# A change to a kernel

A Trainium2 kernel in raw Bass. Each change is traced through the code before it is run; then its result is given, and at the end why.

## The inputs

From the reference program:

~~~python
kernel_name = 'mk_flamingo_gated_d1_seqx_r8_5c7a4e'
~~~

The reference program's inputs, by name, type and shape:

~~~text
x: float32 [4, 256, 256]
ctx_512: float32 [4, 256, 64]
g_xattn: float32 [1]
g_ffn: float32 [1]
L0_xattn_Wq: float32 [64, 64]
L0_xattn_Wk: float32 [64, 64]
L0_xattn_gamma_raw: float32 []
L0_ffn_gate_w: float32 [8, 256]
L0_ffn_w_gate: float32 [8, 256, 176]
L0_ffn_w_up: float32 [8, 256, 176]
L0_ffn_w_down: float32 [8, 176, 256]
L0_ffn_sw_gate: float32 [256, 704]
L0_ffn_sw_up: float32 [256, 704]
L0_ffn_sw_down: float32 [704, 256]
L0_ffn_shared_gate_w: float32 [256, 1]
~~~

## The kernel

This version passes the check below. Parts that the changes do not touch are left out, as marked.

~~~python
from contextlib import ExitStack
import concourse.bass as bass
from concourse import mybir
ALU = mybir.AluOpType
ACT = mybir.ActivationFunctionType
F32 = mybir.dt.float32
F32R = mybir.dt.float32r
U32 = mybir.dt.uint32
P = 128
NB, NTOK, D, DC = 4, 256, 256, 64
KD = D // P
E, EI, SI = 8, 176, 704
MOE_CH = E * EI // P
CHUNKS = (E * EI + SI) // P
SH_CH = CHUNKS - MOE_CH
TAIL = E * EI + SI - CHUNKS * P
PAIRS = CHUNKS // 2
SLOTS = PAIRS + 1
TOPK = int(NTOK * 0.3)
ROUNDS = (TOPK + 7) // 8
EPS = 1e-5
CW = 10
TOPK_DONE = [1, 2, 4, 6, 8, ROUNDS]
C_SLOT = SH_CH // 2
C_SLOTS = PAIRS - C_SLOT
BIG = 3.0e38
assert 2 * PAIRS == CHUNKS and TAIL == 64 and NTOK == 2 * P
PIECE = 1024
PIECES = []
# ... lines 30 to 32 left out
C_IOTA, C_HALF, C_SCAL, C_GW = P, P + 8, P + 9, P + 12
CONST = C_GW + KD * CW
WCOLS = PIECE * (len(PIECES) - 1) + 512
RING = 5
EARLY = 7
WARM_LOAD, WARM_COPY, WARM_TOPK, WARM_Y = 7, 3, 7, 12
def gu_at(chunk):
    n = PIECES.index(("tail", CHUNKS) if chunk == CHUNKS else ("gu", chunk - chunk % 2))
    return n, n * PIECE + (0 if chunk == CHUNKS else 512 * (chunk % 2))
def wd_at(chunk):
    n = PIECES.index(("tail", CHUNKS) if chunk == CHUNKS else ("wd", chunk - chunk % 4))
    return n, n * PIECE + (256 if chunk == CHUNKS else 256 * (chunk % 4))
def is_expert(chunk):
    return SH_CH <= chunk < CHUNKS
def build(nc, x, qk_in, const, wpack, out):
    x_v = x.rearrange("b (r p) d -> p (b r) d", p=P)
    out_v = out.rearrange("b (r p) d -> p (b r) d", p=P)
    NSLOT = NB * SLOTS
    with ExitStack() as ctx:
        def sb(name, shape, dt=F32):
            return ctx.enter_context(nc.sbuf_tensor(name, shape, dt))
        def sem(name):
            return ctx.enter_context(nc.semaphore(name))
        def bank(name):
            return ctx.enter_context(nc.psum_tensor(name, [P, 512], F32))
        gate_ps = [bank("gate0"), bank("gate1")]
        up_ps = [bank("up0"), bank("up1")]
        sim_ps = bank("sim_ps")
        down_ps = [bank("down0"), bank("down1")]
        misc_ps = bank("misc")
        c_ps = sim_ps
        xs = sb("xs", [P, 2 * NB, D])
        qk_sb = sb("qk_sb", [DC, 2 * DC + NB * NTOK])
        w_qk = qk_sb[:, 0:2 * DC]
        ctxT = qk_sb[:, 2 * DC:]
        qT = sb("qT", [DC, NB * NTOK])
        kT = sb("kT", [DC, NB * NTOK])
# ... lines 70 to 77 left out
        coef = sb("coef", [P, 4])
        c_res, c_adj, c_ffn = coef[:, 1:2], coef[:, 2:3], tscal[:, 1:2]
        gw = sb("gw", [P, KD, 2 * CW], F32R)
        shared_w = sb("shared_w", [P, NB, 2])
        raw = sb("raw", [P, RING, PIECE])
        w_hi = sb("w_hi", [P, WCOLS], F32R)
        w_lo = sb("w_lo", [P, WCOLS], F32R)
        sim = sb("sim", [P, NB, 2, NTOK])
        work = sb("work", [P, 2, NTOK])
        top8 = sb("top8", [P, 2, 8])
        th1 = sb("th1", [P, 2, NTOK])
        adj = sb("adj", [P, 2, NTOK])
        st1 = sb("st1", [P, 2, 6])
        mv1 = sb("mv1", [P, NB, 2, 2])
# ... lines 92 to 108 left out
        c_sb = sb("c_sb", [P, 2, NTOK])
        act_in = sb("act_in", [P, 1])
        act_out = sb("act_out", [P, 1])
        silu_sb = sb("silu_sb", [P, 2, 512])
        h32 = sb("h32", [P, 2, 512])
        h_hi = sb("h_hi", [P, 3, 512], F32R)
        h_lo = sb("h_lo", [P, 3, 512], F32R)
        qk0_in, ctx_in, const_in = (sem(n) for n in ("qk0_in", "ctx_in", "const_in"))
        c_in = sem("c_in")
# ... lines 118 to 120 left out
        qk_ready, sim_ready, adjT_ready, yT_ready, logit_ready, cT_ready = (sem(n) for n in (
            "qk_ready", "sim_ready", "adjT_ready", "yT_ready", "logit_ready", "cT_ready"))
        gu_ready, down_done = sem("gu_ready"), sem("down_done")
        tscal_done, q_copied, sim_copied, tanh_done, th1_done, base_done = (sem(n) for n in (
            "tscal_done", "q_copied", "sim_copied", "tanh_done", "th1_done", "base_done"))
        yhi_done, tdz_done, cT_copied, silu_done, hhi_done, whi_done = (sem(n) for n in (
            "yhi_done", "tdz_done", "cT_copied", "silu_done", "hhi_done", "whi_done"))
        zeroed, xstat_step, mv1_done, topk_step, adj_done, x2a_done, x2_done = (sem(n) for n in (
            "zeroed", "xstat_step", "mv1_done", "topk_step", "adj_done", "x2a_done", "x2_done"))
        stat2_step, mv2_done, y_done, ylo_done, route_step, dz_done, comb_done = (sem(n) for n in (
            "stat2_step", "mv2_done", "y_done", "ylo_done", "route_step", "dz_done", "comb_done"))
        t2_done, hid_done, moe_added, out_done, k_copied, shared_done = (sem(n) for n in (
            "t2_done", "hid_done", "moe_added", "out_done", "k_copied", "shared_done"))
        lg_copied, tail_lo_done = sem("lg_copied"), sem("tail_lo_done")
        gw_split, coef_step, ln1_step, ln1_done = (sem(n) for n in (
            "gw_split", "coef_step", "ln1_step", "ln1_done"))
        rs2_step, rs2_done, wlo_done, hlo_done = (sem(n) for n in (
            "rs2_step", "rs2_done", "wlo_done", "hlo_done"))
        def later_sim_bank(b):
            return {1: sim_ps, 2: down_ps[0], 3: up_ps[1]}[b]
        def sim_bank(b, r):
            if b == 0:
                return (misc_ps, down_ps[1])[r][:, 0:NTOK]
            return later_sim_bank(b)[:, r * NTOK:(r + 1) * NTOK]
        def batches_of_sim(b):
            return b + 2
        def yT_bank(b, k):
            return down_ps[0][:, 0:NTOK] if b == 0 and k == 1 else misc_ps[:, k * NTOK:(k + 1) * NTOK]
        def halves_of_y(b, k):
            return 1 + k if b == 0 else b + 2
        def qk_bank(b):
            return (up_ps[1], gate_ps[0], gate_ps[1], up_ps[0])[b]
        def hidden_made(eng, s):
            if C_SLOT <= s % SLOTS < PAIRS:
                eng.wait_ge(hid_done, s // SLOTS * C_SLOTS + s % SLOTS - C_SLOT + 1)
            else:
                eng.wait_ge(t2_done, s + 1)
        def low_made(eng, s):
            if s % SLOTS == PAIRS:
                eng.wait_ge(tail_lo_done, s // SLOTS + 1)
            else:
                eng.wait_ge(hlo_done, s // SLOTS * PAIRS + s % SLOTS + 1)
        block = ctx.enter_context(nc.Block())
        @block.sync
        def _(sp):
            def spread_c(b):
                sp.wait_ge(cT_copied, b + 1)
                if b >= 2:
                    sp.wait_ge(hid_done, C_SLOTS * (b - 1))
                sp.dma_start(c_sb[:, b % 2, :], cT[:, None, :].to_broadcast([E, P // E, NTOK])).then_inc(c_in, 16)
            first = 2 * DC + NTOK
            sp.dma_start(qk_sb[:, 0:first], qk_in[:, 0:first]).then_inc(qk0_in, 16)
            sp.dma_start(xs[:, 0:2, :], x_v[:, 0:2, :]).then_inc(x_in[0], 16)
            for n in range(len(PIECES)):
                if n == len(PIECES) - 1:
# ... lines 176 to 180 left out
                if n == 0:
                    sp.dma_start(qk_sb[:, first:], qk_in[:, first:]).then_inc(ctx_in, 16)
                if 1 <= n < NB:
                    b = n
                    sp.dma_start(xs[:, 2 * b:2 * b + 2, :], x_v[:, 2 * b:2 * b + 2, :]).then_inc(x_in[b], 16)
            for b in range(NB):
                if b + 1 < NB:
                    spread_c(b + 1)
                for i in (2 * b, 2 * b + 1):
                    sp.wait_ge(out_done, i + 1)
                    sp.dma_start(out_v[:, i, :], xs[:, i, :]).then_inc(out_sent, 16)
            sp.wait_ge(out_sent, 16 * 2 * NB)
        @block.tensor
        def _(pe):
            def query_key(b, ps):
                pe.matmul(ps[:, 0:NTOK], w_qk, ctxT[:, b * NTOK:(b + 1) * NTOK],
                          start=True, stop=True).then_inc(qk_ready, 1)
            def similarity(b):
                pe.wait_ge(q_copied, b + 1)
                pe.wait_ge(k_copied, b + 1)
                for r in range(2):
                    i = 2 * b + r
                    pe.matmul(sim_bank(b, r), qT[:, i * P:(i + 1) * P], kT[:, b * NTOK:(b + 1) * NTOK],
                              start=True, stop=True).then_inc(sim_ready, 1)
            def transpose_adj(b):
                for c in range(2):
                    pe.wait_ge(adj_done, 2 * b + c + 1)
                    for r in range(2):
                        last = pe.transpose(misc_ps[:, r * NTOK + c * P:r * NTOK + (c + 1) * P],
                                            adj[:, c, r * P:(r + 1) * P], ident)
                last.then_inc(adjT_ready, 1)
            def transpose_y(b):
                for r in range(2):
                    pe.wait_ge(y_done, 2 * b + r + 1)
                    for k in range(KD):
                        half = pe.transpose(yT_bank(b, k)[:, r * P:(r + 1) * P], y[:, r, k * P:(k + 1) * P], ident)
                        if r == 1:
                            half.then_inc(yT_ready, 1)
            def logits(b):
                pe.wait_ge(yhi_done, halves_of_y(b, 1))
                pe.wait_ge(ylo_done, halves_of_y(b, 1))
                pe.wait_ge(gw_split, 2)
                for r in range(2):
                    for k in range(KD):
                        at = slice(k * NTOK + r * P, k * NTOK + (r + 1) * P)
                        base = r * 2 * CW
                        pe.matmul(misc_ps[:, base:base + 2 * CW], yT_hi[:, b, at], gw[:, k, :],
                                  start=(k == 0), stop=False, skip_group_check=True)
                        last = pe.matmul(misc_ps[:, base:base + CW], yT_lo[:, b, at], gw[:, k, 0:CW],
                                         start=False, stop=(k == KD - 1), skip_group_check=True)
                last.then_inc(logit_ready, 1)
            def transpose_comb(b):
                pe.wait_ge(comb_done, b + 1)
                for r in range(2):
                    last = pe.transpose(misc_ps[0:E, r * P:(r + 1) * P], comb[:, r, :], ident)
                last.then_inc(cT_ready, 1)
            def gate_up(s, between=None):
                g, m = s // SLOTS, s % SLOTS
                if s >= 2:
                    pe.wait_ge(silu_done, s - 1)
                    pe.wait_ge(t2_done, s - 1)
                chunks = (2 * m, 2 * m + 1) if m < PAIRS else (CHUNKS,)
                for q, c in enumerate(chunks):
                    n, col = gu_at(c)
                    if g == 0:
                        pe.wait_ge(whi_done, n + 1)
                        pe.wait_ge(wlo_done, n + 1)
                    banks = (gate_ps, up_ps) if m < PAIRS else (gate_ps,)
                    for y_part, made, parts in ((yT_hi, yhi_done, (w_hi, w_lo)), (yT_lo, ylo_done, (w_hi,))):
                        for half, dst in enumerate(banks):
                            for k in range(KD):
                                if m == 0 and q == 0 and half == 0:
                                    pe.wait_ge(made, halves_of_y(g, k))
                                wk = slice(col + (half * KD + k) * P, col + (half * KD + k + 1) * P)
                                for w in parts:
                                    last = pe.matmul(dst[s % 2][:, q * NTOK:(q + 1) * NTOK], w[:, wk],
                                                     y_part[:, g, k * NTOK:(k + 1) * NTOK],
                                                     start=(y_part is yT_hi and k == 0 and w is w_hi),
                                                     stop=(y_part is yT_lo and k == KD - 1))
                    if q == 0 and between is not None:
                        between()
                last.then_inc(gu_ready, 1)
            def down(s):
                g, m = s // SLOTS, s % SLOTS
                pe.wait_ge(hhi_done, s + 1)
                if m == 0 and g >= 1:
                    pe.wait_ge(out_done, 2 * g)
                if m == C_SLOT and g >= 1:
                    pe.wait_ge(moe_added, g)
                chunks = (2 * m, 2 * m + 1)
                if g == 0:
                    piece = wd_at(chunks[-1] if m < PAIRS else CHUNKS)[0]
                    pe.wait_ge(whi_done, piece + 1)
                    pe.wait_ge(wlo_done, piece + 1)
                if m == PAIRS:
                    col = wd_at(CHUNKS)[1]
                    for n, (rows, w) in enumerate(((slice(P - TAIL, P), w_lo), (slice(0, P), w_hi))):
                        if n == 1:
                            low_made(pe, s)
                        for r in range(2):
                            last = pe.matmul(down_ps[1][:, r * D:(r + 1) * D], h_hi[rows, s % 3, r * P:(r + 1) * P],
                                             w[rows, col:col + D], start=False, stop=(n == 1), skip_group_check=True)
                    last.then_inc(down_done, 1)
                    return
                for h, parts in ((h_hi, (w_hi, w_lo)), (h_lo, (w_hi,))):
                    if h is h_lo:
                        low_made(pe, s)
                    for q, c in enumerate(chunks):
                        wc = slice(wd_at(c)[1], wd_at(c)[1] + D)
                        for r in range(2):
                            for w in parts:
                                last = pe.matmul(down_ps[0 if is_expert(c) else 1][:, r * D:(r + 1) * D],
                                                 h[:, s % 3, q * NTOK + r * P:q * NTOK + (r + 1) * P], w[:, wc],
                                                 start=(c in (0, SH_CH) and r == 0 and h is h_hi and w is w_hi),
                                                 stop=(c == CHUNKS - 1 and h is h_lo),
                                                 skip_group_check=True)
                last.then_inc(down_done, 1)
            def keep_warm(n):
                for _ in range(n):
                    pe.matmul(gate_ps[0][:, :], idle[:, 0:P], idle[:, :], start=True, stop=True)
# ... lines 301 to 311 left out
            pe.wait_ge(topk_step, 4 * (ROUNDS - 4))
            keep_warm(WARM_TOPK)
            pe.wait_ge(const_in, 16)
            transpose_adj(0)
            keep_warm(WARM_Y)
            pe.wait_ge(x2_done, 1)
            transpose_y(0)
            pe.wait_ge(sim_copied, batches_of_sim(NB - 1))
            for s in range(NSLOT):
                g, m = s // SLOTS, s % SLOTS
                gate_up(s, between={0: lambda: logits(g), 1: lambda: transpose_comb(g)}.get(m))
                if m == 8 and g + 1 < NB:
                    transpose_y(g + 1)
                if s >= 2:
                    down(s - 2)
                if m == 6 and g + 1 < NB:
                    pe.wait_ge(cT_copied, g + 1)
                    transpose_adj(g + 1)
# ... lines 330 to 332 left out
        def _(act):
            def weights_hi(n):
                w = min(PIECE, WCOLS - n * PIECE)
                act.wait_ge(raw_in[n % RING], 16 * (n // RING + 1))
                act.activation(w_hi[:, n * PIECE:n * PIECE + w], raw[:, n % RING, 0:w], ACT.Copy).then_inc(whi_done, 1)
            def copy_q(b):
                act.wait_ge(qk_ready, b + 1)
                act.activation(qT[:, b * NTOK:(b + 1) * NTOK], qk_bank(b)[0:DC, 0:NTOK], ACT.Copy).then_inc(q_copied, 1)
            def copy_k(b):
                act.activation(kT[:, b * NTOK:(b + 1) * NTOK], qk_bank(b)[DC:2 * DC, 0:NTOK], ACT.Copy).then_inc(k_copied, 1)
            def copy_sim(b):
                if b == 0:
                    for r in range(2):
                        act.wait_ge(topk_step, 3 + r)
                        act.activation(sim[:, 0, r, :], sim_bank(0, r), ACT.Copy).then_inc(sim_copied, 1)
                else:
                    act.wait_ge(sim_ready, 2 * b + 2)
                    act.activation(sim[:, b, :, :], later_sim_bank(b)[:, :], ACT.Copy).then_inc(sim_copied, 1)
            def tanh_sim(b):
                act.wait_ge(sim_copied, batches_of_sim(b))
                if b >= 1:
                    act.wait_ge(adj_done, 2 * b)
                act.activation(th1[:, :, :], sim[:, b, :, :], ACT.Tanh, scale=1.0 / 32).then_inc(tanh_done, 1)
                act.wait_ge(tanh_done, b + 1)
                act.activation(th1[:, :, :], th1[:, :, :], ACT.Copy, bias=1.0).then_inc(th1_done, 1)
            def residual_base(b):
                act.wait_ge(ln1_done, b + 1)
                for r in range(2):
                    act.activation(xs[:, 2 * b + r, :], xs[:, 2 * b + r, :], ACT.Identity,
                                   bias=ln1[:, b, 3, r:r + 1], scale=ln1[:, b, 2, r:r + 1]).then_inc(base_done, 1)
            def split_y(b):
                if b == 0:
                    for k in range(KD):
                        act.wait_ge(yT_ready, k + 1)
                        act.activation(yT_hi[:, 0, k * NTOK:(k + 1) * NTOK], yT_bank(0, k), ACT.Copy).then_inc(yhi_done, 1)
                else:
                    act.wait_ge(yT_ready, KD * (b + 1))
                    act.activation(yT_hi[:, b, :], misc_ps[:, :], ACT.Copy).then_inc(yhi_done, 1)
            def copy_cT(b):
                act.wait_ge(cT_ready, b + 1)
                if b >= 1:
                    act.wait_ge(c_in, 16 * b)
                act.activation(cT[:, :], misc_ps[0:E, 0:NTOK], ACT.Copy).then_inc(cT_copied, 1)
            def silu(s):
                act.wait_ge(gu_ready, s + 1)
                if s >= 2:
                    act.wait_ge(t2_done, s - 1)
                if s % SLOTS < PAIRS:
                    act.activation(silu_sb[:, s % 2, :], gate_ps[s % 2][:, :], ACT.Silu).then_inc(silu_done, 1)
                else:
                    act.activation(silu_sb[P - TAIL:P, s % 2, 0:NTOK], gate_ps[s % 2][0:TAIL, 0:NTOK],
                                   ACT.Silu).then_inc(silu_done, 1)
            def hidden_hi(s):
                hidden_made(act, s)
                if s >= 3:
                    act.wait_ge(down_done, s - 2)
                rows, cols = (slice(0, P), 512) if s % SLOTS < PAIRS else (slice(P - TAIL, P), NTOK)
                act.activation(h_hi[rows, s % 3, 0:cols], h32[rows, s % 2, 0:cols], ACT.Copy).then_inc(hhi_done, 1)
            act.wait_ge(zeroed, 2)
            act.activation(act_out[:, :], act_in[:, :], ACT.Silu)
            act.wait_ge(const_in, 16)
            act.activation(tscal[:, 0:2], scal_sb[:, 0:2], ACT.Tanh).then_inc(tscal_done, 1)
            act.activation(tscal[:, 2:3], scal_sb[:, 2:3], ACT.Tanh, scale=0.5).then_inc(tscal_done, 1)
            copy_q(0)
            weights_hi(0)
            copy_sim(0)
            tanh_sim(0)
            for n in range(1, EARLY):
                weights_hi(n)
                if n == 1:
                    for b in range(1, NB):
                        copy_q(b)
# ... lines 405 to 407 left out
                if 2 <= n <= NB:
                    copy_sim(n - 1)
            split_y(0)
            tanh_sim(1)
            for s in range(NSLOT):
                g, m = s // SLOTS, s % SLOTS
                if m == 0:
                    act.wait_ge(dz_done, g + 1)
                    act.activation(tdz[:, :, :], dz[:, :, :], ACT.Tanh, scale=0.5).then_inc(tdz_done, 1)
                if m == 1:
                    copy_cT(g)
                silu(s)
                if g == 0 and EARLY + m < len(PIECES):
                    weights_hi(EARLY + m)
                if m == 3 and g + 1 < NB:
                    residual_base(g + 1)
                if m == 8 and g + 1 < NB:
                    split_y(g + 1)
                if m == 8 and g + 1 < NB:
                    hidden_hi(s - 1)
                if m != 7 or g + 1 == NB:
                    hidden_hi(s)
                if m == 8 and g + 2 < NB:
                    tanh_sim(g + 2)
        @block.vector
        def _(dve):
            def stats(tile, st, mv, step, done, count):
                for r in range(2):
                    dve.bn_stats(st[:, r, :], tile[:, r, :]).then_inc(step, 1)
                for r in range(2):
                    dve.wait_ge(step, 2 * count + r + 1)
                    dve.bn_aggr(mv[:, r, :], st[:, r, :]).then_inc(done, 1)
            def x_stats(b):
                dve.wait_ge(x_in[b], 16)
                if b >= 1:
                    dve.wait_ge(mv1_done, 2 * b)
                stats(xs[:, 2 * b:2 * b + 2, :], st1, mv1[:, b, :, :], xstat_step, mv1_done, b)
            def topk_rounds(b, first, end):
                def follow(n):
                    if n >= 2:
                        dve.wait_ge(topk_step, n - 1)
                def source(k, r):
                    if k > 0:
                        return work[:, r, :]
                    return sim_bank(0, r) if b == 0 else sim[:, b, r, :]
                for k in range(first, end):
                    n = b * (4 * ROUNDS - 2) + 4 * k
                    for r in range(2):
                        if k == 0:
                            dve.wait_ge(*((sim_ready, r + 1) if b == 0 else (sim_copied, batches_of_sim(b))))
                        follow(n + r)
                        dve.max(top8[:, r, :], source(k, r)).then_inc(topk_step, 1)
                    if k < ROUNDS - 1:
                        for r in range(2):
                            follow(n + 2 + r)
                            dve.match_replace(work[:, r, :], top8[:, r, :], source(k, r),
                                              -BIG).then_inc(topk_step, 1)
            def adjacency(b):
                kth = TOPK - 8 * (ROUNDS - 1) - 1
                dve.wait_ge(th1_done, b + 1)
                if b >= 1:
                    dve.wait_ge(adjT_ready, b)
                for r in range(2):
                    dve.wait_ge(topk_step, (b + 1) * (4 * ROUNDS - 2) - 1 + r)
                    dve.scalar_tensor_tensor(adj[:, r, :], sim[:, b, r, :], top8[:, r, kth:kth + 1], th1[:, r, :],
                                             ALU.is_ge, ALU.mult).then_inc(adj_done, 1)
                dve.wait_ge(adj_done, 2 * (b + 1))
                dve.wait_ge(base_done, 2 * (b + 1))
                xb = xs[:, 2 * b:2 * b + 2, :]
                dve.scalar_tensor_tensor(xb, adj[:, :, :], c_adj, xb, ALU.mult, ALU.add).then_inc(x2a_done, 1)
            def finish_x2(b):
                xb = xs[:, 2 * b:2 * b + 2, :]
                dve.wait_ge(x2a_done, b + 1)
                dve.wait_ge(adjT_ready, b + 1)
                dve.scalar_tensor_tensor(xb, misc_ps[:, :].rearrange("p (r n) -> p r n", r=2), c_adj, xb,
                                         ALU.mult, ALU.add).then_inc(x2_done, 1)
                dve.wait_ge(x2_done, b + 1)
                stats(xb, st2, mv2, stat2_step, mv2_done, b)
            def normalise(b):
                dve.wait_ge(rs2_done, b + 1)
                if b >= 1:
                    dve.wait_ge(yT_ready, KD * b)
                for r in range(2):
                    dve.tensor_scalar(y[:, r, :], xs[:, 2 * b + r, :], mv2[:, r, 0:1], rs2[:, 1, r:r + 1],
                                      ALU.subtract, ALU.mult).then_inc(y_done, 1)
            def y_lo(b):
                if b == 0:
                    for k in range(KD):
                        at = slice(k * NTOK, (k + 1) * NTOK)
                        dve.wait_ge(yhi_done, halves_of_y(0, k))
                        dve.tensor_tensor(yT_lo[:, 0, at], yT_bank(0, k), yT_hi[:, 0, at].bitcast(F32),
                                          ALU.subtract).then_inc(ylo_done, 1)
                else:
                    dve.wait_ge(yhi_done, halves_of_y(b, 1))
                    dve.tensor_tensor(yT_lo[:, b, :], misc_ps[:, :], yT_hi[:, b, :].bitcast(F32),
                                      ALU.subtract).then_inc(ylo_done, 1)
            ROUTE = 11
            def route_first(b):
# ... lines 506 to 509 left out
                dve.wait_ge(lg_copied, b + 1)
                dve.tensor_tensor(lg[:, :, :], both[:, :, 1, :], lg[:, :, :], ALU.add).then_inc(route_step, 1)
                dve.wait_ge(route_step, n + 1)
                for r in range(2):
                    dve.max(lmax[:, r, :], lg[:, r, 0:E]).then_inc(route_step, 1)
                dve.wait_ge(route_step, n + 3)
                dve.tensor_tensor(dz[:, :, 1:2], lmax[:, :, 0:1], lmax[:, :, 1:2], ALU.subtract).then_inc(route_step, 1)
# ... lines 517 to 522 left out
                dve.wait_ge(route_step, n + 7)
                dve.tensor_tensor(pick[:, :, :, :], iota8[:, None, None, :].to_broadcast([P, 2, 2, E]),
                                  lidf[:, :, :, None].to_broadcast([P, 2, 2, E]), ALU.is_equal).then_inc(route_step, 1)
            def route_second(b):
                n = b * ROUTE + 8
                dve.wait_ge(tdz_done, b + 1)
                dve.tensor_scalar(wts[:, :, 0:2], tdz[:, :, :], 0.5, 0.5, ALU.mult, ALU.add).then_inc(route_step, 1)
                dve.tensor_scalar(wts[:, :, 2:3], tdz[:, :, 1:2], -0.5, 0.5, ALU.mult, ALU.add).then_inc(route_step, 1)
                dve.wait_ge(route_step, n + 2)
                dve.tensor_tensor(pick[:, :, :, :], pick[:, :, :, :], wts[:, :, 1:3, None].to_broadcast([P, 2, 2, E]),
                                  ALU.mult).then_inc(route_step, 1)
                dve.wait_ge(route_step, n + 3)
                if b >= 1:
                    dve.wait_ge(cT_ready, b)
                dve.tensor_tensor(comb[:, :, :], pick[:, :, 0, :], pick[:, :, 1, :], ALU.add).then_inc(comb_done, 1)
                dve.tensor_scalar(shared_w[:, b, :], wts[:, :, 0], c_ffn, None, ALU.mult).then_inc(shared_done, 1)
            def hidden_up(s):
                g, m = s // SLOTS, s % SLOTS
                rows, cols, up = (slice(0, P), 512, up_ps) if m < PAIRS else (slice(P - TAIL, P), NTOK, gate_ps)
                dve.wait_ge(silu_done, s + 1)
                if s >= 2:
                    low_made(dve, s - 2)
                h = h32[rows, s % 2, 0:cols]
                dve.tensor_tensor(h, silu_sb[rows, s % 2, 0:cols], up[s % 2][rows, 0:cols], ALU.mult).then_inc(t2_done, 1)
            def hidden_c(s):
                g, m = s // SLOTS, s % SLOTS
                if not C_SLOT <= m < PAIRS:
                    return
                first = max(2 * m, SH_CH)
                dve.wait_ge(t2_done, s + 1)
                dve.wait_ge(c_in, 16 * (g + 1))
                chunks = 2 * m + 2 - first
                h = h32[:, s % 2, (first - 2 * m) * NTOK:2 * NTOK].rearrange("p (q n) -> p q n", n=NTOK)
                dve.tensor_tensor(h, h, c_sb[:, g % 2, None, :].to_broadcast([P, chunks, NTOK]),
                                  ALU.mult).then_inc(hid_done, 1)
            def tail_lo(g):
                s = g * SLOTS + PAIRS
                dve.wait_ge(hhi_done, s + 1)
                dve.wait_ge(down_done, s - 2)
                dve.tensor_tensor(h_hi[0:TAIL, s % 3, 0:NTOK], h32[P - TAIL:P, s % 2, 0:NTOK],
                                  h_hi[P - TAIL:P, s % 3, 0:NTOK].bitcast(F32), ALU.subtract).then_inc(tail_lo_done, 1)
            def add_moe(b):
                xb = xs[:, 2 * b:2 * b + 2, :]
                dve.wait_ge(down_done, SLOTS * b + PAIRS)
                dve.scalar_tensor_tensor(xb, down_ps[0][:, :].rearrange("p (r n) -> p r n", r=2), c_ffn, xb,
                                         ALU.mult, ALU.add).then_inc(moe_added, 1)
            def add_shared(b):
                dve.wait_ge(moe_added, b + 1)
                dve.wait_ge(shared_done, b + 1)
                dve.wait_ge(down_done, SLOTS * (b + 1))
                for r in range(2):
                    xr = xs[:, 2 * b + r, :]
                    dve.scalar_tensor_tensor(xr, down_ps[1][:, r * D:(r + 1) * D], shared_w[:, b, r:r + 1], xr,
                                             ALU.mult, ALU.add).then_inc(out_done, 1)
            dve.memset(idle[:, :], 0.0).then_inc(zeroed, 1)
            dve.memset(act_in[:, :], 0.0).then_inc(zeroed, 1)
            dve.wait_ge(qk_ready, 1)
            dve.tensor_copy(kT[:, 0:NTOK], qk_bank(0)[DC:2 * DC, 0:NTOK]).then_inc(k_copied, 1)
            x_stats(0)
            topk_rounds(0, 0, ROUNDS)
# ... lines 583 to 587 left out
            for s in range(NSLOT):
                g, m = s // SLOTS, s % SLOTS
                b = g + 1
                if m == 0:
# ... lines 592 to 596 left out
                    route_second(g)
                if 2 < m < 5 and b < NB:
                    topk_rounds(b, *TOPK_DONE[m:m + 2])
                if m == 7 and b < NB:
                    finish_x2(b)
                    if b + 1 < NB:
                        x_stats(b + 1)
                    normalise(b)
                if m == 8 and b < NB:
                    y_lo(b)
                hidden_up(s)
                hidden_c(s)
                if m == 0 and g >= 1:
                    add_moe(g - 1)
                if m == 1 and g >= 1:
                    add_shared(g - 1)
                if m <= 2 and b < NB:
                    topk_rounds(b, *TOPK_DONE[m:m + 2])
                if m == 5 and b < NB:
                    adjacency(b)
            tail_lo(NB - 1)
# ... lines 618 to 620 left out
        def _(pool):
            def ln1_coefficients(b):
                v = ln1[:, b, :, :]
                n = 4 * b
                pool.wait_ge(mv1_done, 2 * (b + 1))
                pool.tensor_scalar(v[:, 0, :], mv1[:, b, :, 1], EPS, None, ALU.add).then_inc(ln1_step, 1)
                pool.wait_ge(ln1_step, n + 1)
                pool.tensor_tensor(v[:, 1, :], v[:, 0, :], half_col, ALU.pow).then_inc(ln1_step, 1)
                pool.wait_ge(ln1_step, n + 2)
                pool.tensor_scalar(v[:, 1, :], v[:, 1, :], c_res, None, ALU.mult).then_inc(ln1_step, 1)
                pool.wait_ge(ln1_step, n + 3)
                pool.tensor_scalar(v[:, 2, :], v[:, 1, :], 1.0, None, ALU.add)
                pool.tensor_tensor(v[:, 3, :], v[:, 1, :], mv1[:, b, :, 0], ALU.mult).then_inc(ln1_step, 1)
                pool.wait_ge(ln1_step, n + 4)
                pool.tensor_scalar(v[:, 3, :], v[:, 3, :], -1.0, None, ALU.mult).then_inc(ln1_done, 1)
            def rstd2(b):
                pool.wait_ge(mv2_done, 2 * (b + 1))
                pool.tensor_scalar(rs2[:, 0, :], mv2[:, :, 1], EPS, None, ALU.add).then_inc(rs2_step, 1)
                pool.wait_ge(rs2_step, b + 1)
                pool.tensor_tensor(rs2[:, 1, :], rs2[:, 0, :], half_col, ALU.pow).then_inc(rs2_done, 1)
            def weights_lo(n):
                w = min(PIECE, WCOLS - n * PIECE)
                cols = slice(n * PIECE, n * PIECE + w)
                pool.wait_ge(whi_done, n + 1)
                pool.tensor_tensor(w_lo[:, cols], raw[:, n % RING, 0:w], w_hi[:, cols].bitcast(F32),
                                   ALU.subtract).then_inc(wlo_done, 1)
            def hidden_lo(s):
                pool.wait_ge(hhi_done, s + 1)
                pool.tensor_tensor(h_lo[:, s % 3, :], h32[:, s % 2, :], h_hi[:, s % 3, :].bitcast(F32),
                                   ALU.subtract).then_inc(hlo_done, 1)
            half_col = minus_half.to_broadcast([P, 2])
            pool.dma_start(const_sb[:, :], const).then_inc(const_in, 16)
            pool.wait_ge(tscal_done, 2)
            pool.tensor_scalar(coef[:, 3:4], tscal[:, 2:3], 0.125, 0.125, ALU.mult, ALU.add).then_inc(coef_step, 1)
            pool.tensor_scalar(coef[:, 0:1], tscal[:, 2:3], -0.5, 0.5, ALU.mult, ALU.add).then_inc(coef_step, 1)
            pool.wait_ge(coef_step, 2)
            pool.tensor_tensor(coef[:, 2:3], coef[:, 3:4], tscal[:, 0:1], ALU.mult).then_inc(coef_step, 1)
            pool.tensor_tensor(coef[:, 1:2], coef[:, 0:1], tscal[:, 0:1], ALU.mult).then_inc(coef_step, 1)
            pool.wait_ge(coef_step, 4)
            ln1_coefficients(0)
# ... lines 661 to 679 left out
_SHAPE = (NB, NTOK, D)
def kernel(x, ctx_512, g_xattn, g_ffn, L0_xattn_Wq, L0_xattn_Wk, L0_xattn_gamma_raw, L0_ffn_gate_w, L0_ffn_w_gate,
# ... lines 682 to 686 left out
    a = np.asarray
    def side_by_side(shared, experts):
        rows = experts.reshape(D, E, MOE_CH, P // E).transpose(0, 2, 1, 3).reshape(D, E * EI)
        return np.concatenate([shared[:, :SH_CH * P], rows, shared[:, SH_CH * P:]], axis=1)
    gate = side_by_side(a(L0_ffn_sw_gate), a(L0_ffn_w_gate).transpose(1, 0, 2))
    up = side_by_side(a(L0_ffn_sw_up), a(L0_ffn_w_up).transpose(1, 0, 2))
# ... lines 693 to 697 left out
    for n, (kind, c) in enumerate(PIECES):
# ... lines 699 to 703 left out
        else:
            both = np.concatenate([gate[:, whole:], up[:, whole:]], axis=1)
            wpack[:, at:at + 256] = both.reshape(KD, P, P).transpose(1, 0, 2).reshape(P, KD * P)
            wpack[:, at + 256:at + 512] = np.tile(down[whole:], (2, 1))
# ... lines 708 to 725 left out
    aps = [nc.dram_tensor(n, v.shape, mybir.dt.from_np(v.dtype), kind="ExternalInput").ap() for n, v in arrays.items()]
    out = nc.dram_tensor("out", _SHAPE, F32, kind="ExternalOutput").ap()
# ... lines 728 to 731 left out
~~~

## The check

Each version is built for the chip and then run in the instruction-level simulator with its race detector on. The run must end, and the outputs must be finite and agree with the reference within bounds. A version can fail by a data race, a semaphore race, a deadlock, NaN or inf, wrong values, a read of memory that it has not written, or a refusal by the build. The simulator fills memory that was never written with NaN and refuses most reads of bytes that still belong to an earlier tile. The race detector takes semaphore waits and drains, with what follows from them, as order. Queue order serves between TensorE's matmuls and transposes, except in the row-tile case below; on another engine it does not order a compute instruction's write after an earlier compute instruction's read, whatever the distance. It also counts as data races, when nothing orders them, two engines on one PSUM bank and 32-partition quadrant, reads included; two matmuls from different row tiles of one tiling mode into one bank and quadrant; and two Pool instructions in which different Q7 cores both read or both write the same 16 partitions, the cores being counted from each operand's start partition. A wait on an engine's compute instruction covers its earlier compute instructions. Most reads of SBUF or PSUM bytes last written under another tensor's name are refused, padding included.

## Change 1, to the kernel above

~~~diff
--- before.py
+++ after.py
@@ -60,7 +60,7 @@
         sim_ps = bank("sim_ps")
         down_ps = [bank("down0"), bank("down1")]
         misc_ps = bank("misc")
-        c_ps = sim_ps
+        th_ps = sim_ps
         xs = sb("xs", [P, 2 * NB, D])
         qk_sb = sb("qk_sb", [DC, 2 * DC + NB * NTOK])
         w_qk = qk_sb[:, 0:2 * DC]
@@ -82,7 +82,7 @@
         raw = sb("raw", [P, RING, PIECE])
         w_hi = sb("w_hi", [P, WCOLS], F32R)
         w_lo = sb("w_lo", [P, WCOLS], F32R)
-        sim = sb("sim", [P, NB, 2, NTOK])
+        sim = sb("sim", [P, NB - 1, 2, NTOK])
         work = sb("work", [P, 2, NTOK])
         top8 = sb("top8", [P, 2, 8])
         th1 = sb("th1", [P, 2, NTOK])
@@ -142,19 +142,20 @@
             if b == 0:
                 return (misc_ps, down_ps[1])[r][:, 0:NTOK]
             return later_sim_bank(b)[:, r * NTOK:(r + 1) * NTOK]
-        def batches_of_sim(b):
-            return b + 2
+        def th1_of(b, r):
+            return th1[:, r, :] if b == 0 else th_ps[:, r * NTOK:(r + 1) * NTOK]
+        def base_bank(b):
+            return gate_ps[1] if b == 0 else th_ps
+        def adjT_bank(b):
+            return up_ps[0] if b == 0 else misc_ps
         def yT_bank(b, k):
             return down_ps[0][:, 0:NTOK] if b == 0 and k == 1 else misc_ps[:, k * NTOK:(k + 1) * NTOK]
         def halves_of_y(b, k):
             return 1 + k if b == 0 else b + 2
         def qk_bank(b):
             return (up_ps[1], gate_ps[0], gate_ps[1], up_ps[0])[b]
-        def hidden_made(eng, s):
-            if C_SLOT <= s % SLOTS < PAIRS:
-                eng.wait_ge(hid_done, s // SLOTS * C_SLOTS + s % SLOTS - C_SLOT + 1)
-            else:
-                eng.wait_ge(t2_done, s + 1)
+        def shared_cols(m):
+            return min(max(SH_CH - 2 * m, 0), 2) * NTOK
         def low_made(eng, s):
             if s % SLOTS == PAIRS:
                 eng.wait_ge(tail_lo_done, s // SLOTS + 1)
@@ -206,7 +207,7 @@
                 for c in range(2):
                     pe.wait_ge(adj_done, 2 * b + c + 1)
                     for r in range(2):
-                        last = pe.transpose(misc_ps[:, r * NTOK + c * P:r * NTOK + (c + 1) * P],
+                        last = pe.transpose(adjT_bank(b)[:, r * NTOK + c * P:r * NTOK + (c + 1) * P],
                                             adj[:, c, r * P:(r + 1) * P], ident)
                 last.then_inc(adjT_ready, 1)
             def transpose_y(b):
@@ -274,12 +275,11 @@
                     pe.wait_ge(wlo_done, piece + 1)
                 if m == PAIRS:
                     col = wd_at(CHUNKS)[1]
-                    for n, (rows, w) in enumerate(((slice(P - TAIL, P), w_lo), (slice(0, P), w_hi))):
-                        if n == 1:
-                            low_made(pe, s)
+                    low_made(pe, s)
+                    for w in (w_hi, w_lo):
                         for r in range(2):
-                            last = pe.matmul(down_ps[1][:, r * D:(r + 1) * D], h_hi[rows, s % 3, r * P:(r + 1) * P],
-                                             w[rows, col:col + D], start=False, stop=(n == 1), skip_group_check=True)
+                            last = pe.matmul(down_ps[1][:, r * D:(r + 1) * D], h_hi[:, s % 3, r * P:(r + 1) * P],
+                                             w[:, col:col + D], start=False, stop=(w is w_lo), skip_group_check=True)
                     last.then_inc(down_done, 1)
                     return
                 for h, parts in ((h_hi, (w_hi, w_lo)), (h_lo, (w_hi,))):
@@ -315,8 +315,8 @@
             transpose_adj(0)
             keep_warm(WARM_Y)
             pe.wait_ge(x2_done, 1)
+            pe.wait_ge(sim_copied, NB - 1)
             transpose_y(0)
-            pe.wait_ge(sim_copied, batches_of_sim(NB - 1))
             for s in range(NSLOT):
                 g, m = s // SLOTS, s % SLOTS
                 gate_up(s, between={0: lambda: logits(g), 1: lambda: transpose_comb(g)}.get(m))
@@ -341,24 +341,31 @@
             def copy_k(b):
                 act.activation(kT[:, b * NTOK:(b + 1) * NTOK], qk_bank(b)[DC:2 * DC, 0:NTOK], ACT.Copy).then_inc(k_copied, 1)
             def copy_sim(b):
+                act.wait_ge(sim_ready, 2 * b + 2)
+                act.activation(sim[:, b - 1, :, :], later_sim_bank(b)[:, :], ACT.Copy).then_inc(sim_copied, 1)
+            def tanh_sim(b):
                 if b == 0:
                     for r in range(2):
                         act.wait_ge(topk_step, 3 + r)
-                        act.activation(sim[:, 0, r, :], sim_bank(0, r), ACT.Copy).then_inc(sim_copied, 1)
-                else:
-                    act.wait_ge(sim_ready, 2 * b + 2)
-                    act.activation(sim[:, b, :, :], later_sim_bank(b)[:, :], ACT.Copy).then_inc(sim_copied, 1)
-            def tanh_sim(b):
-                act.wait_ge(sim_copied, batches_of_sim(b))
-                if b >= 1:
-                    act.wait_ge(adj_done, 2 * b)
-                act.activation(th1[:, :, :], sim[:, b, :, :], ACT.Tanh, scale=1.0 / 32).then_inc(tanh_done, 1)
-                act.wait_ge(tanh_done, b + 1)
-                act.activation(th1[:, :, :], th1[:, :, :], ACT.Copy, bias=1.0).then_inc(th1_done, 1)
+                        act.activation(th1[:, r, :], sim_bank(0, r), ACT.Tanh, scale=1.0 / 32).then_inc(tanh_done, 1)
+                    act.wait_ge(tanh_done, 2)
+                    act.activation(th1[:, :, :], th1[:, :, :], ACT.Copy, bias=1.0).then_inc(th1_done, 1)
+                    return
+                act.wait_ge(sim_copied, b)
+                if b >= 2:
+                    act.wait_ge(x2a_done, b)
+                act.activation(th_ps[:, :], sim[:, b - 1, :, :], ACT.Tanh, scale=1.0 / 32).then_inc(tanh_done, 1)
+                act.wait_ge(tanh_done, b + 2)
+                act.activation(th_ps[:, :], th_ps[:, :], ACT.Copy, bias=1.0).then_inc(th1_done, 1)
             def residual_base(b):
                 act.wait_ge(ln1_done, b + 1)
-                for r in range(2):
-                    act.activation(xs[:, 2 * b + r, :], xs[:, 2 * b + r, :], ACT.Identity,
+                if b == 0:
+                    act.wait_ge(q_copied, 3)
+                    act.wait_ge(k_copied, 3)
+                else:
+                    act.wait_ge(adj_done, 2 * (b + 1))
+                for r in range(2):
+                    act.activation(base_bank(b)[:, r * D:(r + 1) * D], xs[:, 2 * b + r, :], ACT.Identity,
                                    bias=ln1[:, b, 3, r:r + 1], scale=ln1[:, b, 2, r:r + 1]).then_inc(base_done, 1)
             def split_y(b):
                 if b == 0:
@@ -374,16 +381,22 @@
                     act.wait_ge(c_in, 16 * b)
                 act.activation(cT[:, :], misc_ps[0:E, 0:NTOK], ACT.Copy).then_inc(cT_copied, 1)
             def silu(s):
+                m = s % SLOTS
                 act.wait_ge(gu_ready, s + 1)
                 if s >= 2:
                     act.wait_ge(t2_done, s - 1)
-                if s % SLOTS < PAIRS:
-                    act.activation(silu_sb[:, s % 2, :], gate_ps[s % 2][:, :], ACT.Silu).then_inc(silu_done, 1)
+                if m < PAIRS:
+                    shared = shared_cols(m)
+                    if shared < 512:
+                        last = act.activation(gate_ps[s % 2][:, shared:], gate_ps[s % 2][:, shared:], ACT.Silu)
+                    if shared > 0:
+                        last = act.activation(silu_sb[:, s % 2, 0:shared], gate_ps[s % 2][:, 0:shared], ACT.Silu)
+                    last.then_inc(silu_done, 1)
                 else:
                     act.activation(silu_sb[P - TAIL:P, s % 2, 0:NTOK], gate_ps[s % 2][0:TAIL, 0:NTOK],
                                    ACT.Silu).then_inc(silu_done, 1)
             def hidden_hi(s):
-                hidden_made(act, s)
+                act.wait_ge(t2_done, s + 1)
                 if s >= 3:
                     act.wait_ge(down_done, s - 2)
                 rows, cols = (slice(0, P), 512) if s % SLOTS < PAIRS else (slice(P - TAIL, P), NTOK)
@@ -395,7 +408,6 @@
             act.activation(tscal[:, 2:3], scal_sb[:, 2:3], ACT.Tanh, scale=0.5).then_inc(tscal_done, 1)
             copy_q(0)
             weights_hi(0)
-            copy_sim(0)
             tanh_sim(0)
             for n in range(1, EARLY):
                 weights_hi(n)
@@ -419,7 +431,7 @@
                 silu(s)
                 if g == 0 and EARLY + m < len(PIECES):
                     weights_hi(EARLY + m)
-                if m == 3 and g + 1 < NB:
+                if m == 6 and g + 1 < NB:
                     residual_base(g + 1)
                 if m == 8 and g + 1 < NB:
                     split_y(g + 1)
@@ -449,12 +461,12 @@
                 def source(k, r):
                     if k > 0:
                         return work[:, r, :]
-                    return sim_bank(0, r) if b == 0 else sim[:, b, r, :]
+                    return sim_bank(0, r) if b == 0 else sim[:, b - 1, r, :]
                 for k in range(first, end):
                     n = b * (4 * ROUNDS - 2) + 4 * k
                     for r in range(2):
                         if k == 0:
-                            dve.wait_ge(*((sim_ready, r + 1) if b == 0 else (sim_copied, batches_of_sim(b))))
+                            dve.wait_ge(*((sim_ready, r + 1) if b == 0 else (sim_copied, b)))
                         follow(n + r)
                         dve.max(top8[:, r, :], source(k, r)).then_inc(topk_step, 1)
                     if k < ROUNDS - 1:
@@ -469,17 +481,18 @@
                     dve.wait_ge(adjT_ready, b)
                 for r in range(2):
                     dve.wait_ge(topk_step, (b + 1) * (4 * ROUNDS - 2) - 1 + r)
-                    dve.scalar_tensor_tensor(adj[:, r, :], sim[:, b, r, :], top8[:, r, kth:kth + 1], th1[:, r, :],
+                    scores = sim_bank(0, r) if b == 0 else sim[:, b - 1, r, :]
+                    dve.scalar_tensor_tensor(adj[:, r, :], scores, top8[:, r, kth:kth + 1], th1_of(b, r),
                                              ALU.is_ge, ALU.mult).then_inc(adj_done, 1)
+            def finish_x2(b):
+                xb = xs[:, 2 * b:2 * b + 2, :]
                 dve.wait_ge(adj_done, 2 * (b + 1))
                 dve.wait_ge(base_done, 2 * (b + 1))
-                xb = xs[:, 2 * b:2 * b + 2, :]
-                dve.scalar_tensor_tensor(xb, adj[:, :, :], c_adj, xb, ALU.mult, ALU.add).then_inc(x2a_done, 1)
-            def finish_x2(b):
-                xb = xs[:, 2 * b:2 * b + 2, :]
+                dve.scalar_tensor_tensor(xb, adj[:, :, :], c_adj, base_bank(b)[:, :].rearrange("p (r n) -> p r n", r=2),
+                                         ALU.mult, ALU.add).then_inc(x2a_done, 1)
                 dve.wait_ge(x2a_done, b + 1)
                 dve.wait_ge(adjT_ready, b + 1)
-                dve.scalar_tensor_tensor(xb, misc_ps[:, :].rearrange("p (r n) -> p r n", r=2), c_adj, xb,
+                dve.scalar_tensor_tensor(xb, adjT_bank(b)[:, :].rearrange("p (r n) -> p r n", r=2), c_adj, xb,
                                          ALU.mult, ALU.add).then_inc(x2_done, 1)
                 dve.wait_ge(x2_done, b + 1)
                 stats(xb, st2, mv2, stat2_step, mv2_done, b)
@@ -536,25 +549,31 @@
                     dve.wait_ge(cT_ready, b)
                 dve.tensor_tensor(comb[:, :, :], pick[:, :, 0, :], pick[:, :, 1, :], ALU.add).then_inc(comb_done, 1)
                 dve.tensor_scalar(shared_w[:, b, :], wts[:, :, 0], c_ffn, None, ALU.mult).then_inc(shared_done, 1)
-            def hidden_up(s):
+            def hidden(s):
                 g, m = s // SLOTS, s % SLOTS
-                rows, cols, up = (slice(0, P), 512, up_ps) if m < PAIRS else (slice(P - TAIL, P), NTOK, gate_ps)
                 dve.wait_ge(silu_done, s + 1)
                 if s >= 2:
                     low_made(dve, s - 2)
-                h = h32[rows, s % 2, 0:cols]
-                dve.tensor_tensor(h, silu_sb[rows, s % 2, 0:cols], up[s % 2][rows, 0:cols], ALU.mult).then_inc(t2_done, 1)
-            def hidden_c(s):
-                g, m = s // SLOTS, s % SLOTS
-                if not C_SLOT <= m < PAIRS:
+                if m == PAIRS:
+                    rows = slice(P - TAIL, P)
+                    dve.tensor_tensor(h32[rows, s % 2, 0:NTOK], silu_sb[rows, s % 2, 0:NTOK],
+                                      gate_ps[s % 2][rows, 0:NTOK], ALU.mult).then_inc(t2_done, 1)
                     return
-                first = max(2 * m, SH_CH)
-                dve.wait_ge(t2_done, s + 1)
-                dve.wait_ge(c_in, 16 * (g + 1))
-                chunks = 2 * m + 2 - first
-                h = h32[:, s % 2, (first - 2 * m) * NTOK:2 * NTOK].rearrange("p (q n) -> p q n", n=NTOK)
-                dve.tensor_tensor(h, h, c_sb[:, g % 2, None, :].to_broadcast([P, chunks, NTOK]),
-                                  ALU.mult).then_inc(hid_done, 1)
+                shared = shared_cols(m)
+                if shared < 512:
+                    dve.wait_ge(c_in, 16 * (g + 1))
+                    h = h32[:, s % 2, shared:].rearrange("p (q n) -> p q n", n=NTOK)
+                    dve.tensor_tensor(h, gate_ps[s % 2][:, shared:].rearrange("p (q n) -> p q n", n=NTOK),
+                                      c_sb[:, g % 2, None, :].to_broadcast([P, 2 - shared // NTOK, NTOK]),
+                                      ALU.mult).then_inc(hid_done, 1)
+                if shared > 0:
+                    last = dve.tensor_tensor(h32[:, s % 2, 0:shared], silu_sb[:, s % 2, 0:shared],
+                                             up_ps[s % 2][:, 0:shared], ALU.mult)
+                if shared < 512:
+                    dve.wait_ge(hid_done, g * C_SLOTS + m - C_SLOT + 1)
+                    h = h32[:, s % 2, shared:]
+                    last = dve.tensor_tensor(h, h, up_ps[s % 2][:, shared:], ALU.mult)
+                last.then_inc(t2_done, 1)
             def tail_lo(g):
                 s = g * SLOTS + PAIRS
                 dve.wait_ge(hhi_done, s + 1)
@@ -604,8 +623,7 @@
                     normalise(b)
                 if m == 8 and b < NB:
                     y_lo(b)
-                hidden_up(s)
-                hidden_c(s)
+                hidden(s)
                 if m == 0 and g >= 1:
                     add_moe(g - 1)
                 if m == 1 and g >= 1:
~~~

### Trace

1. The diff in order.
   - `c_ps` becomes `th_ps`, still the bank `sim_ps`.
   - `sim` drops to NB-1 batches.
   - Helpers `th1_of`, `base_bank`, `adjT_bank` and `shared_cols` arrive; `batches_of_sim` and `hidden_made` leave.
   - `transpose_adj(0)` goes to `up_ps[0]`.
   - The tail of `down` uses all 128 rows with both `w_hi` and `w_lo`.
   - PE waits `sim_copied >= 3` before `transpose_y(0)`.
   - `copy_sim` serves b >= 1 only. `tanh_sim(0)` reads PSUM, and later batches write `th_ps`.
   - `residual_base` writes `gate_ps[1]` or `th_ps`, and moves from m == 3 to m == 6.
   - `silu` works in place in `gate_ps` for expert columns, and `hidden_hi` waits on `t2_done` in place of `hidden_made`.
   - `topk_rounds` and `adjacency` index `b - 1`; the base addition moves into `finish_x2`.
   - `hidden_up` and `hidden_c` merge into `hidden`, with `hid_done` now coming before `t2_done`.

2. Constants: E*EI = 1408, MOE_CH = 11, CHUNKS = 16, SH_CH = 5, PAIRS = 8, SLOTS = 9, C_SLOT = 2, C_SLOTS = 6. `shared_cols` gives 512, 512, 256, 0, ..., 0 for m = 0 to 7, so slot 2 has chunk 4 shared and chunk 5 expert. SBUF shrinks by 2 KiB per partition.

3. Batch 0 scores now stay in `misc_ps` and `down_ps[1]`. Does a PE write overtake `adjacency(0)`? `transpose_adj(0)` goes to `up_ps[0]`. The first printed write into `misc_ps` is `transpose_y(0)`, after `pe.wait_ge(x2_done, 1)`, and `finish_x2` follows `adj_done >= 2`. `down_ps[1]` is first written by `down(0)` at s = 2. `tanh_sim(0)` reads half r after `topk_step >= 3 + r`. The steps are max 1, max 2, replace 3, replace 4, so the DVE's round-0 read of each bank is complete. DVE returns to those banks after `th1_done >= 1`, which follows `tanh_done >= 2`. No bank is shared in time.

4. `up_ps[0]` is `qk_bank(3)`. The similarity calls fall in the left-out PE lines before `transpose_adj(0)`, and none is printed after it. `similarity(3)` waits `q_copied >= 4` and `k_copied >= 4`, so ACT has finished with the bank. `gate_up(0)` overwrites it only after `x2_done >= 1`, which follows the DVE read of `adjT_bank(0)`.

5. `gate_ps[1]` is `qk_bank(2)` and receives `base_bank(0)`. The function waits `q_copied >= 3` and `k_copied >= 3`. Since `k_copied` has a DVE increment and ACT increments, can the wrong three meet the wait? ACT reaches its later copies after `tanh_sim(0)`, which needs `topk_step`, hence `sim_ready`, hence the DVE copy. The DVE increment is therefore first, and 3 means batches 0 to 2. The call to `residual_base(0)` and the ACT `copy_k` calls are left out, so their placement is not judged. `keep_warm` touches only `gate_ps[0]`, and `gate_up(1)` follows `x2_done`.

6. `th_ps` life. `similarity(1)` fills it and `copy_sim(1)` empties it; `tanh_sim(1)` waits `sim_copied >= 1`. Its copy waits `tanh_done >= 3`, matching two increments from batch 0 plus one. `adjacency(1)` waits `th1_done >= 2`, and `residual_base(1)` waits `adj_done >= 4` before overwriting. `finish_x2(1)` waits `base_done >= 4`, and `tanh_sim(2)` waits `x2a_done >= 2`, which is that read. The last case, b = 3, waits `tanh_done >= 5` and `x2a_done >= 3`, which also match. ACT and DVE never meet in this bank.

7. Operand legality. The Trainium skill's PSUM page allows a VectorE instruction one PSUM tensor input. `adjacency(0)` takes PSUM scores with SBUF `th1`; later batches take SBUF `sim` with `th_ps`. `finish_x2` pairs `adj` with the base bank, then `adjT` with `xb`. In `hidden` the pairs are gate with `c_sb`, `silu_sb` with up, h with up, and at m == PAIRS `silu_sb` with gate. Each has one PSUM input, and all PSUM writes are fp32. The ACT form with 512 columns on one side and [2, 256] on the other has equal counts and a merely exchanged direction.

8. The removed `adj_done` wait at the end of `adjacency` had also closed reads of `top8`. Does the next `topk_rounds` overwrite `top8` too early? In the loop `adjacency(b)` is at m = 5 and `finish_x2(b)` at m = 7 waits `adj_done >= 2(b+1)`. The next batch's rounds come after that. For batch 0 the prologue lines are left out; no printed line places a `top8` write between the two. For `adj`, `finish_x2` waits its own `x2a_done`, and `adjT_ready` covers PE.

9. `xs` is now first overwritten by DVE, after bn_stats reads on DVE. Queue order would not suffice, but `base_done` follows `ln1_done`, which follows `mv1_done`, which follows the statistics. The same chain covers the ACT read and the `coef` value behind `c_adj`, because Pool waits `coef_step >= 4` before `ln1`.

10. In-place silu. At s, PE has raised `gu_ready` s+1. The two activations share one increment on the last, and a wait on it covers the first. DVE reads gate after `silu_done >= s+1`. PE rewrites at s+2 after `t2_done >= s+1`, and `t2_done` sits on the last DVE operation. The next matmul group uses start, so ACT-written PSUM values do not enter its sum.

11. `hidden` at m = 2: the expert half is written and raises `hid_done` to 6g+1. The shared half follows, then the wait for `g * 6 + 1`, then the multiply by up. At m = 7 the wait is 6g+6. In slots 0 and 1 `last` is the shared product. Before any h32 write, `low_made(s-2)` covers Pool and, through `hhi_done`, ACT. The `c_sb` reader is the `hid_done` instruction itself, so `spread_c(b)` waiting `6(b-1)` is exact.

12. Tail: `tail_lo` fills rows 0 to 63 of `h_hi`, ACT fills 64 to 127, and `np.tile(down[whole:], (2, 1))` supplies both weight halves. Full rows with `w_lo` add only the low-times-low product. `low_made` plus `hhi_done` cover both halves before either matmul.

13. Cycle search. ACT at m = 6 waits for `adjacency(b)` at DVE m = 5. Among other waits, DVE there needs `silu(5)`, `th1_done` and finished rounds, these three earlier on ACT or DVE. DVE at m = 7 needs `base_done` from ACT m = 6 and `adjT_ready` from PE m = 6, and neither needs DVE m = 7. At m = 8 `hidden_hi(s-1)` waits for DVE slot 7, past those points. The advanced `sim_copied >= 3` wait depends on ACT n = 4, before `split_y(0)`. It also protects `down_ps[0]` in `transpose_y(0)`. No cycle appears.

14. Left-out lines could use a removed name; the printed ones do not. The riskiest new access is `tanh_sim(b)` overwriting the residual base in `th_ps`, closed by `act.wait_ge(x2a_done, b)`. No fault was found in printed lines, and the forecast is a pass.

Verdict before the run: it passes the check (chance of passing: 87 in 100).

### Result

The version passed the check.

## Why change 1 passed

A near version failed with a data race:

~~~text
RaceCondition: Single-core race (core 0)
WRITE(gate1) without proper synchronization with prior op READ(gate1) which is Activation instruction #12, but this WRITE is only synchronized with Activation instructions through #7.
Prior Instruction I-1700 : ACT Activation wait:S[qk_ready]>=3 out=[dt.float32@qT_set+512:[[1024, 64], [1, 256]]] in=[dt.float32@gate1_set:[[512, 64], [1, 256]], 0, 1, 0] func=ActivationFunctionType.Copy  update:S[q_copied]++1
[cut]
~~~

From that version to this one:

~~~diff
--- before.py
+++ after.py
@@ -316,6 +316,6 @@
             keep_warm(WARM_Y)
             pe.wait_ge(x2_done, 1)
+            pe.wait_ge(sim_copied, NB - 1)
             transpose_y(0)
-            pe.wait_ge(sim_copied, NB - 1)
             for s in range(NSLOT):
                 g, m = s // SLOTS, s % SLOTS
@@ -360,5 +360,8 @@
             def residual_base(b):
                 act.wait_ge(ln1_done, b + 1)
-                if b >= 1:
+                if b == 0:
+                    act.wait_ge(q_copied, 3)
+                    act.wait_ge(k_copied, 3)
+                else:
                     act.wait_ge(adj_done, 2 * (b + 1))
                 for r in range(2):
~~~

Batch 0's residual base now goes to `gate_ps[1]`, which is also `qk_bank(2)`. ACT itself reads that bank in `copy_q(2)` and `copy_k(2)`, then overwrites it in `residual_base(0)`. The check's stated rule decides: outside TensorE, queue order does not order a compute instruction's write after an earlier compute instruction's read, whatever the distance. `act.wait_ge(q_copied, 3)` and `act.wait_ge(k_copied, 3)` supply the missing order.

The near version has only `if b >= 1:` there, so batch 0 waits for `ln1_done` alone. Its message names the read as I-1700, ACT #12. It writes `qT` from column 512 (2 x 256) and updates `q_copied`, so it is `copy_q(2)` on 64 partitions of gate1. The writer is not named; it is likely the first activation of `residual_base(0)`. "Only synchronized ... through #7" fits `act.wait_ge(tanh_done, 2)`: counting the printed ACT calls, the second tanh of `tanh_sim(0)` is #7.

`copy_k(2)` reads partitions 64 to 127 of the same bank, hence the second wait. A version lacking only that wait was not run. In the kernel before the change the base was written back into `xs`, so this write to gate1 did not exist. Whether ACT's FIFO would keep the near version right on a chip was not run.

The trace in hindsight. The forecast was right. Step 5 decided it: it found the bank shared with `qk_bank(2)`, quoted both thresholds and showed why a `k_copied` of 3 means batches 0 to 2. It did not spell out that ACT's own queue order is no protection in the check. Step 5 rested on left-out lines for the `residual_base(0)` and `copy_k` calls, step 8 on the left-out DVE prologue, and step 4 on the left-out similarity calls. The pass settles those doubts for the simulator, along with step 14's about removed names. Step 14 named `tanh_sim(b)` in `th_ps` as the riskiest access; the near run shows the gate1 write is one that really fails without its waits.

To carry over. When an ACT result is redirected into a PSUM bank that ACT read earlier, look for a wait or an explicit drain that covers each of those reads, directly or through another engine's waits, over all partitions they cover, since the check does not accept queue order for a compute instruction's write after an earlier compute instruction's read there.
